# A change to a kernel

A Trainium2 kernel in Tile for eight cores. Each change is traced through the code before it is run; then its result is given, and at the end why.

## The inputs

From the reference program:

~~~python
kernel_name = 'mk_xattn_ffn_d1_seqx_r8_701e8e'
~~~

The reference program's inputs, by name, type and shape, before any split over the cores:

~~~text
x: bfloat16 [4, 256, 256]
ctx_2048: bfloat16 [4, 256, 256]
mask_BxS2_ff1: bfloat16 [4, 256]
L0_xattn_Wq: bfloat16 [256, 256]
L0_xattn_bq: bfloat16 [256]
L0_xattn_Wk: bfloat16 [256, 256]
L0_xattn_bk: bfloat16 [256]
L0_xattn_Wv: bfloat16 [256, 256]
L0_xattn_bv: bfloat16 [256]
L0_xattn_Wqf: bfloat16 [64, 16]
L0_xattn_Wkf: bfloat16 [64, 16]
L0_xattn_Wo: bfloat16 [256, 256]
L0_xattn_bo: bfloat16 [256]
L0_ffn_gate_w: bfloat16 [256, 8]
L0_ffn_w1: bfloat16 [8, 256, 1024]
L0_ffn_b1: bfloat16 [8, 1024]
L0_ffn_w2: bfloat16 [8, 1024, 256]
L0_ffn_b2: bfloat16 [8, 256]
L0_ffn_wd: bfloat16 [8, 256, 32]
L0_ffn_wu: bfloat16 [8, 32, 256]
L0_ffn_sw1: bfloat16 [256, 1024]
L0_ffn_sb1: bfloat16 [1024]
L0_ffn_sw2: bfloat16 [1024, 256]
L0_ffn_sb2: bfloat16 [256]
L0_ffn_swd: bfloat16 [256, 32]
L0_ffn_swu: bfloat16 [32, 256]
~~~

## The kernel

This version passes the check below.

~~~python
import numpy as np
import ml_dtypes
from concourse import mybir
from concourse.masks import make_identity
F32 = mybir.dt.float32
BF = mybir.dt.bfloat16
ALU = mybir.AluOpType
ACT = mybir.ActivationFunctionType
ALL = ("core_a", "core_b", "hbm")
PAIR = ("core_a", "core_b")
GROUPS = [list(range(8))]
CAP = 160
NS = 2 * CAP
NA = 128
NB = NS - NA
def input_shard_spec():
    spec = {
        "x": (PAIR, "hbm", None),
        "ctx_2048": (PAIR, None, None),
        "mask_BxS2_ff1": (PAIR, None),
    }
    for n in ("w1", "w2", "wd", "wu"):
        spec["L0_ffn_" + n] = (ALL, None, None)
    for n in ("b1", "b2"):
        spec["L0_ffn_" + n] = (ALL, None)
    return spec
def _const_b():
    p = np.arange(128)
    center = np.concatenate([np.eye(256) - 1.0 / 256, np.zeros((256, 1)), np.full((256, 1), 1.0 / 256)], axis=1)
    tri = (p[:, None] <= p[None, :]).astype(np.float64)
    pos = np.arange(CAP) + 1
    slot = np.concatenate([pos[:128], -pos[:128], pos[128:], -pos[128:]])
    iota = np.broadcast_to(slot[None, :], (128, NS))
    ipart = np.stack([slot[0:128], slot[128:256], np.tile(slot[256:320], 2)], axis=1)
    eps = np.zeros((128, 8, 17))
    hi = float(np.float32(1e-8).astype(ml_dtypes.bfloat16))
    eps[0, :, 16] = hi
    eps[1, :, 16] = 1e-8 - hi
    vcol = np.zeros((128, 1))
    root = float(np.sqrt(256 * 1e-5))
    vcol[0] = float(np.float32(root).astype(ml_dtypes.bfloat16))
    vcol[1] = root - vcol[0]
    return np.concatenate([center[0:128], center[128:256], tri, iota, eps.reshape(128, 136), ipart, vcol], axis=1).astype(ml_dtypes.bfloat16)
def kernel(tc, ins, outs):
    nc = tc.nc
    W = {k.replace("L0_xattn_", "").replace("L0_ffn_", ""): v for k, v in ins.items()}
    cb_d = nc.inline_tensor(_const_b(), name="cst_b")
    with tc.sbuf_pool(name="sb", bufs=1) as sb, tc.psum_pool(name="psp", bufs=8) as pp:
        def T(shape, dt, name):
            return sb.tile(shape, dt, name=name)
        comm = dict(
            every=T([128, 8, 256], BF, "every"),
            oh=T([128, 8, 2], BF, "oh"),
            slots=nc.dram_tensor("slot_rows", [8, 128], BF),
            yA=T([128, 8, 256], BF, "yAall"),
            yB=T([128, 8, 256], BF, "yBall"),
            yC=T([128, 9, 256], BF, "yCall"),
            ofull=T([128, 8, 256], BF, "ofull"),
        )
        ET = mybir.EngineType
        warm = T([128, 512], BF, "warm")
        nc.vector.memset(warm[:], 0.0)
        ident = T([128, 128], BF, "ident")
        eps = T([128, 1], F32, "eps")
        nc.gpsimd.memset(eps[:], 1e-5)
        scr = T([128, 2], F32, "scr")
        nc.scalar.activation(out=scr[:, 0:1], in_=eps[:], func=ACT.Sqrt)
        with (
            tc.collective(replica_groups=GROUPS, shared_outs=[v[:] for v in comm.values()], sems=11) as cc,
            tc.manual_schedule(engines={ET.PE, ET.Activation, ET.DVE, ET.Pool, ET.SP}),
        ):
            _body(tc, nc, ins, outs[0], W, cb_d, sb, pp, T, comm, cc, warm, eps, scr, ident)
def _body(tc, nc, ins, out, W, cb_d, sb, pp, T, comm, cc, warm, eps, scr, ident):
    every, oh, slots = comm["every"], comm["oh"], comm["slots"]
    yAall, yBall, yCall, ofull = comm["yA"], comm["yB"], comm["yC"], comm["ofull"]
    PE, DVE, SC, PL = nc.tensor, nc.vector, nc.scalar, nc.gpsimd
    def ps(name, dt=F32):
        return pp.tile([128, 512 if dt == F32 else 1024], dt, tag="ps", name=name)
    def bcast(sem, dst, src, **kw):
        cc.remote_dma_broadcast_einops(dst[:], src[:], remote_sem=cc.sems[sem], **kw)
        cc.wait_inc(cc.sems[sem], 16, acquire=[dst[:]])
    AG = dict(repeat="R p f -> S p R f")
    A2A = dict(rearrange="R p S f -> S p R f")
    cb = T([128, 516 + 128 + NS + 140], BF, "cb")
    ctx = T([128, 2, 256], BF, "ctx")
    x = T([128, 256], BF, "x")
    wk = T([128, 2, 256], BF, "wk")
    wq = T([128, 2, 256], BF, "wq")
    wv = T([128, 2, 256], BF, "wv")
    wo = T([128, 2, 256], BF, "wo")
    wf = T([64, 2, 16], BF, "wf")
    bk = T([128, 2], BF, "bk")
    bq = T([128, 2], BF, "bq")
    boc = T([128, 2], BF, "boc")
    msk = T([128, 2], BF, "msk")
    gw = T([128, 2, 8], BF, "gw")
    w1 = T([128, 2, 1024], BF, "w1")
    w2 = T([128, 8, 256], BF, "w2")
    b1 = T([128, 8], BF, "b1")
    b1z = T([128, 1024], BF, "b1z")
    sw1 = T([128, 2, 1024], BF, "sw1")
    sw2 = T([128, 8, 256], BF, "sw2")
    sb1 = T([128, 8], BF, "sb1")
    bvz = T([128, 256], BF, "bvz")
    wd = T([128, 2, 128], BF, "wd")
    wu = T([128, 256], BF, "wu")
    swd = T([128, 2, 128], BF, "swd")
    swu = T([128, 256], BF, "swu")
    Z = T([128, 2, 8, 128], BF, "Z")
    def two(a):
        return a.rearrange("(t p) d -> p t d", p=128)
    def half(a, w):
        return a[128 * w:128 * w + 128].rearrange("(t p) -> p t", p=64)
    def col(a):
        return a.rearrange("(t p) -> p t", p=128)
    ones3 = T([128, 192], BF, "ones3")
    ones = ones3[:, 0:128]
    make_identity(nc, ident[:])
    DVE.memset(Z[:], 0.0)
    DVE.memset(bvz[:], 0.0)
    hd = T([128, NS], BF, "hd")
    hsd = T([128, 128], BF, "hsd")
    for t in (b1z, swd, wd, swu, wu):
        DVE.memset(t[:], 0.0)
    DVE.memset(ones3[:], 1.0)
    ebase = T([128, 8], F32, "ebase")
    DVE.memset(ebase[:], float(np.e))
    for o, i in (
        (ctx[:], two(ins["ctx_2048"][0, :, :])),
        (wk[:], two(W["Wk"][:, :])),
        (wf[:, 0, :], W["Wkf"][:, :]),
        (wf[:, 1, :], W["Wqf"][:, :]),
        (x[:], ins["x"][0, :, :]),
        (wv[:], two(W["Wv"][:, :])),
        (wq[:], two(W["Wq"][:, :])),
        (cb[:], cb_d[:, :]),
        (wo[:], two(W["Wo"][:, :])),
        (bvz[0:1, :], W["bv"][:].unsqueeze(0)),
        (sw1[:], two(W["sw1"][:, :])),
    ):
        nc.sync.dma_start(out=o, in_=i)
    for o, i in (
        (bk[:], col(W["bk"][:])),
        (msk[:], col(ins["mask_BxS2_ff1"][0, :])),
        (bq[0:64], half(W["bq"], 0)),
        (bq[64:128], half(W["bq"], 1)),
        (boc[:], col(W["bo"][:])),
        (gw[:], two(W["gate_w"][:, :])),
    ):
        PL.dma_start(out=o, in_=i)
    msk32 = T([128, 2], F32, "msk32")
    PL.tensor_copy(out=msk32[:], in_=msk[:])
    vext = T([128, 2, 16, 17], BF, "vext")
    PL.tensor_copy(out=vext[:, :, :, 16], in_=msk[:].unsqueeze(2).to_broadcast([128, 2, 16]))
    id32 = T([128, 128], F32, "id32")
    sp = T([128, 16, 8], BF, "sp")
    PL.tensor_copy(out=id32[:], in_=ident[:])
    PL.memset(sp[:], 0.0)
    for t in (hd, hsd):
        PL.memset(t[:], 0.0)
        PL.memset(t[32:33, :], 1.0)
    for o, i in (
        (b1z[0:1, :], W["b1"][0, :].unsqueeze(0)),
        (sb1[:], col(W["sb1"][:])),
        (swd[:, :, 0:32], two(W["swd"][:, :])),
        (w1[:], two(W["w1"][0, :, :])),
        (wd[:, :, 0:32], two(W["wd"][0, :, :])),
        (b1[:], col(W["b1"][0, :])),
        (w2[:], two(W["w2"][0, :, :])),
        (wu[0:32, :], W["wu"][0, :, :]),
        (wu[32:33, :], W["b2"][0, :].unsqueeze(0)),
        (sw2[:], two(W["sw2"][:, :])),
        (swu[0:32, :], W["swu"][:, :]),
        (swu[32:33, :], W["sb2"][:].unsqueeze(0)),
    ):
        nc.sync.dma_start(out=o, in_=i)
    def fill(n, cols=512):
        wm = ps("warm_ps")
        for _ in range(n):
            PE.matmul(wm[:, 0:cols], lhsT=warm[:, 0:128], rhs=warm[:, 0:cols], start=True, stop=True)
    fill(4)
    cen = [cb[:, 0:258], cb[:, 258:516]]
    tri = cb[:, 516:644]
    iota = cb[:, 644:644 + NS]
    epsr = cb[:, 644 + NS:780 + NS]
    vcol = cb[:, 783 + NS:784 + NS]
    ipart = cb[:, 780 + NS:783 + NS]
    def zfill(k, cp):
        zf = Z[0:64, k].rearrange("p a b -> p (a b)")
        diag = zf[:, 0:1008].rearrange("p (a b) -> p a b", b=144)[:, :, 0:16]
        cp(out=diag, in_=wf[:, k, :].unsqueeze(1).to_broadcast([64, 7, 16]))
        cp(out=Z[0:64, k, 7, 112:128], in_=wf[:, k, :])
    def bd_mm(k):
        t = ps("bd_ps", BF)
        for h in range(8):
            c = (h % 4) * 128 + (h // 4) * 64 if k else h * 64
            PE.matmul(t[:, c:c + 64], lhsT=Z[:, k, h, :], rhs=ident[:, 0:64], is_transpose=True, start=True, stop=True)
        return t
    def relu(o, i, eng):
        if eng is SC:
            SC.activation(out=o, in_=i, func=ACT.Relu)
        else:
            DVE.tensor_scalar(out=o, in0=i, scalar1=0.0, scalar2=None, op0=ALU.max)
    def bias(o, i, b, eng):
        if eng is SC:
            SC.activation(out=o, in_=i, func=ACT.Identity, bias=b)
        else:
            DVE.tensor_scalar(out=o, in0=i, scalar1=b, scalar2=None, op0=ALU.add)
    def tp(w, name, heads=True):
        t = ps("tp_" + name, BF)
        for a in range(2):
            for b in range(2):
                o = t[:, b * 256:(b + 1) * 256]
                o = o.rearrange("p (t w x) -> p w t x", t=2, w=2)[:, a] if heads else o[:, a * 128:(a + 1) * 128]
                PE.transpose(o, w[:, a, b * 128:(b + 1) * 128], ident[:])
        return t
    def tpe(t, name):
        o = T([128, 2, 256], BF, "T_" + name)
        DVE.tensor_copy(out=o[:], in_=t[:, 0:512].rearrange("p (a b) -> p a b", a=2))
        return o
    zfill(0, SC.copy)
    tp_ctx = tp(ctx, "ctx", False)
    ctxT = tpe(tp_ctx, "ctx")
    tp_wk = tp(wk, "wk", False)
    wkT = T([128, 2, 256], BF, "T_wk")
    for o in range(2):
        DVE.tensor_copy(out=wkT[:, :, o * 128:o * 128 + 128], in_=tp_wk[:, 0:512].rearrange("p (a b) -> p a b", a=2)[:, :, o * 128:o * 128 + 128])
    zfill(1, SC.copy)
    bd0_ps = bd_mm(0)
    bdk = T([128, 512], BF, "bd0")
    SC.copy(out=bdk[:], in_=bd0_ps[:, 0:512])
    mv1 = T([128, 2], F32, "ln1_mv")
    st1 = T([128, 6], F32, "ln1_st")
    DVE.bn_stats(out=st1[:], in_=x[:])
    DVE.bn_aggr(out=mv1[:], in_=st1[:])
    kT = T([128, 2, 256], BF, "kT")
    for o in range(2):
        t = ps("kt")
        for i in range(2):
            PE.matmul(t[:, 0:256], lhsT=wkT[:, i, o * 128:(o + 1) * 128], rhs=ctxT[:, i, :], start=i == 0, stop=i == 1)
        bias(kT[:, o, :], t[:, 0:256], bk[:, o:o + 1], DVE if o else SC)
    sd1 = T([128, 1], F32, "ln1_sd")
    rs1 = T([128, 1], F32, "ln1_rs")
    SC.activation(out=sd1[:], in_=mv1[:, 1:2], func=ACT.Sqrt, bias=eps[:])
    tp_wv = tp(wv, "wv", False)
    DVE.reciprocal(out=rs1[:], in_=sd1[:])
    xn = T([128, 256], BF, "xn")
    DVE.tensor_scalar(out=xn[:], in0=x[:], scalar1=mv1[:, 0:1], scalar2=rs1[:], op0=ALU.subtract, op1=ALU.mult)
    wvT = tpe(tp_wv, "wv")
    kp = T([128, 2, 1024], BF, "kp")
    def keyfeat(n, g, eng):
        t = ps("kp_ps")
        PE.matmul(t[:, 0:512], lhsT=kT[:, g, n * 128:(n + 1) * 128], rhs=bdk[:], start=True, stop=True)
        relu(kp[:, n].rearrange("p (j w f) -> p w j f", w=2, f=64)[:, g], t[:].rearrange("p (j f) -> p j f", f=64), eng)
    keyfeat(0, 0, SC)
    keyfeat(1, 0, DVE)
    keyfeat(0, 1, SC)
    keyfeat(1, 1, SC)
    bd1_ps = bd_mm(1)
    tp_xn = ps("tp_xn", BF)
    for i in range(2):
        PE.transpose(tp_xn[:, i * 128:(i + 1) * 128], xn[:, i * 128:(i + 1) * 128], ident[:])
    tp_wq = tp(wq, "wq")
    xnT = T([128, 2, 128], BF, "T_xn")
    DVE.tensor_copy(out=xnT[:], in_=tp_xn[:, 0:256].rearrange("p (a b) -> p a b", a=2))
    wqT = tpe(tp_wq, "wq")
    for n in range(2):
        t = ps("v_ps")
        o = t[:, 0:256]
        PE.matmul(o, lhsT=ones, rhs=bvz[:], start=True, stop=False)
        for i in range(2):
            PE.matmul(o, lhsT=ctxT[:, i, n * 128:(n + 1) * 128], rhs=wvT[:, i, :], start=False, stop=i == 1)
        vo, vi = vext[:, n, :, 0:16].rearrange("p (j w) c -> p w j c", w=2), o.rearrange("p (w j c) -> p w j c", w=2, c=16)
        if n:
            DVE.tensor_scalar(out=vo, in0=vi, scalar1=msk[:, n:n + 1], scalar2=None, op0=ALU.mult)
        else:
            SC.activation(out=vo, in_=vi, func=ACT.Copy, scale=msk32[:, n:n + 1])
    bdq = T([128, 512], BF, "bd1")
    DVE.tensor_copy(out=bdq[:], in_=bd1_ps[:, 0:512])
    qT = T([128, 2, 128], BF, "qT")
    for o in range(2):
        t = ps("qt")
        for i in range(2):
            PE.matmul(t[:, 0:128], lhsT=wqT[:, i, o * 128:(o + 1) * 128], rhs=xnT[:, i, :], start=i == 0, stop=i == 1)
        bias(qT[:, o, :], t[:, 0:128], bq[:, o:o + 1], SC)
    qp = T([128, 8, 128], BF, "qp")
    def queryfeat(lo, hi, eng):
        t = ps("qp_ps")
        for p in range(lo, hi):
            PE.matmul(t[:, (p - lo) * 128:(p - lo + 1) * 128], lhsT=bdq[:, (p % 4) * 128:(p % 4 + 1) * 128], rhs=qT[:, p // 4, :], start=True, stop=True)
        relu(qp[:, lo:hi, :], t[:, 0:128 * (hi - lo)].rearrange("p (a b) -> p a b", b=128), eng)
    kv = [ps("kv0"), ps("kv1")]
    kvhi = T([128, 2, 136], BF, "kvhi")
    kvlo = T([128, 2, 136], BF, "kvlo")
    for b in range(2):
        for j in range(4):
            p = b * 4 + j
            for n in range(2):
                PE.matmul(kv[b][:, j * 34:(j + 1) * 34], lhsT=kp[:, n, p * 128:(p + 1) * 128], rhs=vext[:, n, 2 * p:2 * p + 2, :].rearrange("p a b -> p (a b)"), start=n == 0, stop=n == 1)
    for b in range(2):
        DVE.tensor_copy(out=kvhi[:, b, :], in_=kv[b][:, 0:136])
    for b in range(2):
        DVE.tensor_tensor(out=kvlo[:, b, :], in0=kv[b][:, 0:136], in1=kvhi[:, b, :], op=ALU.subtract)
    queryfeat(0, 4, SC)
    queryfeat(4, 6, DVE)
    queryfeat(6, 8, SC)
    t = ps("tp_xT", BF)
    for i in range(2):
        PE.transpose(t[:, i * 128:(i + 1) * 128], x[:, i * 128:(i + 1) * 128], ident[:])
    xT = T([128, 2, 128], BF, "T_xT")
    DVE.tensor_copy(out=xT[:], in_=t[:, 0:256].rearrange("p (a b) -> p a b", a=2))
    gwc_ps = ps("gwc_ps")
    for i in range(2):
        for o in range(2):
            PE.matmul(gwc_ps[:, i * 8:(i + 1) * 8], lhsT=cen[o][:, i * 128:(i + 1) * 128], rhs=gw[:, o, :], start=o == 0, stop=o == 1)
    gwhl = T([128, 2, 16], BF, "gwhl")
    gwv = gwc_ps[:, 0:16].rearrange("p (a b) -> p a b", a=2)
    woT = T([128, 2, 258], BF, "woTc")
    for g in range(2):
        t = ps("wo_ps")
        for o in range(2):
            PE.matmul(t[:, 0:258], lhsT=wo[:, o, g * 128:(g + 1) * 128], rhs=cen[o], start=o == 0, stop=o == 1)
        SC.copy(out=woT[:, g, :], in_=t[:, 0:258])
    DVE.tensor_copy(out=gwhl[:, :, 0:8], in_=gwv)
    DVE.tensor_tensor(out=gwhl[:, :, 8:16], in0=gwv, in1=gwhl[:, :, 0:8], op=ALU.subtract)
    nm = [ps("num_ps0"), ps("num_ps1")]
    for t in nm:
        PE.matmul(t[:, 0:136], lhsT=ones, rhs=epsr, start=True, stop=False)
    for kvx in (kvhi, kvlo):
        for b in range(2):
            for j in range(4):
                for hh in range(2):
                    p = b * 4 + j
                    rows = slice(64 * hh, 64 * hh + 64)
                    PE.matmul(nm[hh][:, p * 17:p * 17 + 17], lhsT=qp[rows, p, :], rhs=kvx[rows, b, j * 34 + hh * 17:j * 34 + hh * 17 + 17], start=False, stop=p == 7 and kvx is kvlo)
    g2_ps = ps("g2_ps")
    for i in range(2):
        for k in range(2):
            for o in range(2):
                PE.matmul(g2_ps[:, i * 8:(i + 1) * 8], lhsT=wo[:, o, i * 128:(i + 1) * 128], rhs=gwhl[:, o, k * 8:(k + 1) * 8], start=k + o == 0, stop=k + o == 2)
    g2 = T([128, 16], F32, "g2")
    SC.copy(out=g2[:], in_=g2_ps[:, 0:16])
    lg_ps = ps("lg_ps")
    x1_ps = ps("x1_ps")
    for i in range(2):
        PE.matmul(x1_ps[:, 0:258], lhsT=xT[:, i, :], rhs=cen[i], start=i == 0, stop=False)
        PE.matmul(x1_ps[:, 0:258], lhsT=boc[:, i:i + 1].to_broadcast([128, 128]), rhs=cen[i], start=False, stop=False)
    PE.matmul(x1_ps[:, 256:257], lhsT=ones, rhs=vcol, start=False, stop=False)
    def lg_early():
        for i in range(2):
            for k in range(2):
                PE.matmul(lg_ps[:, 0:8], lhsT=xT[:, i, :], rhs=gwhl[:, i, k * 8:(k + 1) * 8], start=i + k == 0, stop=False)
                PE.matmul(lg_ps[:, 0:8], lhsT=boc[:, i:i + 1].to_broadcast([128, 128]), rhs=gwhl[:, i, k * 8:(k + 1) * 8], start=False, stop=False)
    rden = T([128, 2, 8], F32, "rden")
    attn = T([128, 256], F32, "attn")
    attnv = attn[:].rearrange("p (h j c) -> p h j c", h=2, c=16)
    attnT = T([128, 2, 128], BF, "attnT")
    attnT32 = T([128, 2, 128], F32, "attnT32")
    for hh in range(2):
        nv = nm[hh][:, 0:136].rearrange("p (h c) -> p h c", c=17)
        DVE.reciprocal(out=rden[:, hh, :], in_=nv[:, :, 16])
    for hh in range(2):
        nv = nm[hh][:, 0:136].rearrange("p (h c) -> p h c", c=17)
        DVE.tensor_tensor(out=attnv[:, hh], in0=nv[:, :, 0:16], in1=rden[:, hh, :].unsqueeze(2).to_broadcast([128, 8, 16]), op=ALU.mult)
    at = []
    for g in range(2):
        t = ps("at_ps")
        PE.transpose(t[:, 0:128], attn[:, g * 128:(g + 1) * 128], id32[:])
        at.append(t)
    SC.copy(out=attnT[:, 0, :], in_=at[0][:, 0:128])
    DVE.tensor_copy(out=attnT[:, 1, :], in_=at[1][:, 0:128])
    SC.copy(out=attnT32[:, 0, :], in_=at[0][:, 0:128])
    DVE.tensor_copy(out=attnT32[:, 1, :], in_=at[1][:, 0:128])
    lg_early()
    for g in range(2):
        PE.matmul(x1_ps[:, 0:258], lhsT=attnT[:, g, :], rhs=woT[:, g, :], start=False, stop=g == 1)
    for i in range(2):
        PE.matmul(lg_ps[:, 0:8], lhsT=attnT32[:, i, :], rhs=g2[:, i * 8:(i + 1) * 8], start=False, stop=i == 1)
    sq = T([128, 257], BF, "sq")
    ssq = T([128, 1], F32, "ssq")
    SC.activation(out=sq[:], in_=x1_ps[:, 0:257], func=ACT.Square, accum_out=ssq[:])
    sd2 = T([128, 1], F32, "sd2")
    SC.activation(out=sd2[:], in_=ssq[:], func=ACT.Sqrt, scale=1.0 / 256)
    rs2 = T([128, 1], F32, "rs2")
    mx = T([128, 8], F32, "mx")
    DVE.max(out=mx[:], in_=lg_ps[:, 0:8])
    pay = T([128, 8, 2], BF, "pay")
    xn2 = T([128, 256], BF, "xn2")
    mcol = T([128, 1], F32, "mcol")
    DVE.tensor_copy(out=mcol[:], in_=x1_ps[:, 257:258])
    DVE.reciprocal(out=rs2[:], in_=sd2[:])
    DVE.tensor_tensor(out=pay[:], in0=lg_ps[:, 0:8].unsqueeze(2).to_broadcast([128, 8, 2]), in1=mx[:, 0:2].unsqueeze(1).to_broadcast([128, 8, 2]), op=ALU.is_equal)
    bcast(0, oh, pay, **A2A)
    for f in range(2):
        SC.activation(out=xn2[:, f * 128:f * 128 + 128], in_=x1_ps[:, f * 128:f * 128 + 128], func=ACT.Copy, scale=rs2[:])
    x1 = T([128, 256], F32, "x1")
    SC.activation(out=x1[:], in_=x1_ps[:, 0:256], func=ACT.Identity, bias=mcol[:])
    for f in range(2):
        cols = slice(f * 128, f * 128 + 128)
        cc.remote_dma_broadcast_einops(every[:, :, cols], xn2[:, cols], remote_sem=cc.sems[1 + 5 * f], **AG)
        cc.wait_inc(cc.sems[1 + 5 * f], 16, acquire=[every[:, :, cols]])
    SC.activation(out=scr[:, 1:2], in_=sd2[:], func=ACT.Gelu)
    dl = T([128, 8], F32, "dl")
    DVE.tensor_scalar(out=dl[:], in0=lg_ps[:, 0:8], scalar1=mx[:, 0:1], scalar2=rs2[:], op0=ALU.subtract, op1=ALU.mult)
    ex = T([128, 8], F32, "ex")
    sx = T([128, 1], F32, "sx")
    rsx = T([128, 1], F32, "rsx")
    PL.tensor_tensor(out=ex[:], in0=ebase[:], in1=dl[:], op=ALU.pow)
    GR = [(0, NA, 4), (NA, NB, 2)]
    hps = {}
    def prefill(gi, q):
        o, n, grp = GR[gi]
        t = hps[gi, q] = ps("h_ps")
        for j in range(grp):
            i = q * grp + j
            PE.matmul(t[:, j * n:(j + 1) * n], lhsT=b1z[:, i * 128:(i + 1) * 128], rhs=ones3[:, 0:n], start=j == 0, stop=False)
    prefill(0, 0)
    prefill(0, 1)
    fill(1)
    xn2T = T([128, 2, 128], BF, "T_xn2")
    for i in range(2):
        t = ps("tp_xn2", BF)
        PE.transpose(t[:, 0:128], xn2[:, i * 128:(i + 1) * 128], ident[:])
        DVE.tensor_copy(out=xn2T[:, i, :], in_=t[:, 0:128])
        if i == 0:
            fill(1, 256)
    hs = T([128, 8, 128], BF, "hs")
    hs_ps = {}
    def up_mm(q, js):
        if q not in hs_ps:
            hs_ps[q] = ps("hs_ps")
        for c in range(2):
            for j in js:
                i = q * 4 + j
                PE.matmul(hs_ps[q][:, j * 128:(j + 1) * 128], lhsT=sw1[:, c, i * 128:(i + 1) * 128], rhs=xn2T[:, c, :], start=c + j == 0, stop=c + j == 4)
    def up_act(q, js=range(4)):
        for j in js:
            i = q * 4 + j
            SC.activation(out=hs[:, i, :], in_=hs_ps[q][:, j * 128:(j + 1) * 128], func=ACT.Gelu, bias=sb1[:, i:i + 1])
    cum_ps = ps("cum_ps")
    ohf = oh[:].rearrange("p r k -> p (r k)")
    PE.matmul(cum_ps[:, 0:16], lhsT=tri, rhs=ohf, start=True, stop=False)
    for d in range(1, 8):
        PE.matmul(cum_ps[:, 2 * d:16], lhsT=ones, rhs=ohf[:, 0:16 - 2 * d], start=False, stop=d == 7)
    cumv = cum_ps[:, 0:16].rearrange("p (r k) -> p r k", k=2)
    wc = T([128, 8, 2], F32, "wcum")
    DVE.tensor_tensor(out=wc[:], in0=cumv, in1=oh[:], op=ALU.mult)
    s2 = T([128, 8, 1], F32, "s2")
    DVE.tensor_tensor(out=s2[:, :, 0], in0=wc[:, :, 0], in1=wc[:, :, 1], op=ALU.subtract)
    up_mm(0, range(4))
    up_act(0)
    up_mm(1, range(4))
    up_act(1, range(2))
    PM = T([128, 8, NS], BF, "PM")
    xd = T([128, 2, NS], BF, "xd")
    sp_ps = ps("sp_ps", BF)
    spT = T([16, 128], BF, "spT")
    p_d = nc.dram_tensor("p_rows", [8, 128], BF)
    spb = T([128, 2, 8, 128], BF, "spb")
    def rows_out():
        nc.sync.dma_start(out=p_d[:, :], in_=spT[8:16, :])
        cc.remote_dma_broadcast_einops(slots[:, :], spT[0:8, :], remote_sem=cc.sems[2], rearrange="R S f -> S R f")
        cc.wait_inc(cc.sems[2], 16, acquire=[slots[:, :]])
        for k, d in enumerate((slots, p_d)):
            nc.sync.dma_start(out=spb[:, k].rearrange("p e t -> p (e t)"), in_=d[:, :].rearrange("k t -> (k t)").unsqueeze(0).to_broadcast([128, 1024]))
    BLK = (1, 0, 2, 3, 4, 5, 6, 7)
    xd_ps = [ps("xd_ps0"), ps("xd_ps1")]
    def dispatch(f, rs):
        for i in rs:
            r = BLK[i]
            n = NS if r else 256
            PE.matmul(xd_ps[f][:, 0:n], lhsT=every[:, r, f * 128:(f + 1) * 128], rhs=PM[:, r, 0:n], start=i == 0, stop=i == 7)
    hsd_ps = ps("hsd_ps")
    for c in range(2):
        PE.matmul(hsd_ps[:, 0:128], lhsT=swd[:, c, :], rhs=xn2T[:, c, :], start=c == 0, stop=c == 1)
    for r in BLK:
        n = NS if r else 256
        DVE.tensor_scalar(out=PM[:, r, 0:n], in0=iota[:, 0:n], scalar1=s2[:, r, :], scalar2=None, op0=ALU.is_equal)
        if r == 3:
            DVE.tensor_copy(out=sp[:, 0, :], in_=s2[:, :, 0])
            DVE.reduce_sum(out=sx[:], in_=ex[:], axis=mybir.AxisListType.X)
        if r == 4:
            DVE.reciprocal(out=rsx[:], in_=sx[:])
        if r == 5:
            DVE.tensor_scalar(out=sp[:, 1, :], in0=ex[:], scalar1=rsx[:], scalar2=5.0, op0=ALU.mult, op1=ALU.mult)
    dispatch(0, range(4))
    dispatch(1, range(2))
    dispatch(0, range(4, 6))
    dispatch(1, range(2, 3))
    PE.transpose(sp_ps[:, 0:128], sp[:].rearrange("p k e -> p (k e)"), ident[:])
    DVE.tensor_copy(out=spT[:], in_=sp_ps[0:16, 0:128])
    up_act(1, range(2, 4))
    rows_out()
    dispatch(0, range(6, 7))
    dispatch(0, range(7, 8))
    dispatch(1, range(3, 4))
    dispatch(1, range(4, 8))
    SC.copy(out=xd[:, 0, :], in_=xd_ps[0][:, 0:NS])
    SC.activation(out=hsd[0:32, :], in_=hsd_ps[0:32, 0:128], func=ACT.Gelu)
    DVE.tensor_copy(out=xd[:, 1, 0:NA], in_=xd_ps[1][:, 0:NA])
    DVE.tensor_copy(out=xd[:, 1, NA:NS], in_=xd_ps[1][:, NA:NS])
    x1sw = T([128, 256], F32, "x1sw")
    half_of = [slice(0, 64), slice(64, 128)]
    c_ps = {}
    ALLC, LOC, HIC = slice(0, 256), slice(0, 128), slice(128, 256)
    ACCS = {"h0": (0, 0, ALLC), "h0x": (0, 1, ALLC), "h1a": (1, 1, LOC), "h1b": (1, 1, HIC), "h1bx": (1, 0, HIC)}
    def shared_down():
        for a in ACCS:
            c_ps[a] = ps("c_ps")
        for i in range(9):
            for a in ("h0", "h1a", "h1b"):
                h, w, cols = ACCS[a]
                PE.matmul(c_ps[a][half_of[w], cols], lhsT=hs[:, i, half_of[h]] if i < 8 else hsd[:, half_of[h]], rhs=(sw2[:, i] if i < 8 else swu)[:, cols], start=i == 0, stop=False)
    PT = []
    for k in range(3):
        d = T([128, 8 if k < 2 else 4, 128], BF, "PT%d" % k)
        PT.append(d)
    spbv = spb[:].rearrange("p k (e two) t -> p k two e t", two=2)
    for w in range(2):
        SC.copy(out=x1sw[half_of[w]], in_=x1[half_of[1 - w]])
    def retmat(k, lo, hi):
        if k < 2:
            e = slice(lo, hi)
            DVE.scalar_tensor_tensor(out=PT[k][:, e], in0=spb[:, 0, e], scalar=ipart[:, k:k + 1], in1=spb[:, 1, e], op0=ALU.is_equal, op1=ALU.mult)
        else:
            for c in range(lo, hi):
                w, h = c % 2, c // 2
                p, t = slice(64 * w, 64 * w + 64), slice(64 * h, 64 * h + 64)
                DVE.scalar_tensor_tensor(out=PT[2][p, :, t], in0=spbv[p, 0, w, :, t], scalar=ipart[p, 2:3], in1=spbv[p, 1, w, :, t], op0=ALU.is_equal, op1=ALU.mult)
    hsb = [T([128, 8, NA], BF, "hA"), T([128, 8, NB], BF, "hB")]
    def up_half(gi, q, c):
        o, n, grp = GR[gi]
        for j in range(grp):
            i = q * grp + j
            PE.matmul(hps[gi, q][:, j * n:(j + 1) * n], lhsT=w1[:, c, i * 128:(i + 1) * 128], rhs=xd[:, c, o:o + n], start=False, stop=j == grp - 1 and c == 1)
        if c:
            SC.activation(out=hsb[gi][:, q * grp:(q + 1) * grp, :], in_=hps[gi, q][:, 0:grp * n].rearrange("p (a b) -> p a b", a=grp), func=ACT.Gelu)
    def up(gi, q):
        o, n, grp = GR[gi]
        t = ps("h_ps")
        for j in range(grp):
            i = q * grp + j
            for c in range(2):
                PE.matmul(t[:, j * n:(j + 1) * n], lhsT=w1[:, c, i * 128:(i + 1) * 128], rhs=xd[:, c, o:o + n], start=c == 0, stop=c == 1)
        for j in range(grp):
            i = q * grp + j
            SC.activation(out=hsb[gi][:, i, :], in_=t[:, j * n:(j + 1) * n], func=ACT.Gelu, bias=b1[:, i:i + 1])
    def down(name):
        gi = int(name != "A")
        if name == "C":
            t = ps("y_ps")
            for i in range(4):
                for w in range(2):
                    PE.matmul(t[64 * w:64 * w + 64, 0:256], lhsT=hsb[1][:, 4 * w + i, 128:192], rhs=w2[:, 4 * w + i, :], start=i == 0, stop=i == 3 and w == 1)
            PE.matmul(t[0:64, 0:256], lhsT=hd[:, 256:320], rhs=wu[:], start=False, stop=True)
            ya = T([128, 256], F32, "yCa")
            y = T([128, 256], BF, "yC")
            SC.copy(out=ya[64:128, :], in_=t[0:64, 0:256])
            DVE.tensor_tensor(out=y[64:128, :], in0=t[64:128, 0:256], in1=ya[64:128, :], op=ALU.add)
            ys[name] = y[64:128, :]
            return
        so = lo = 0
        t = ps("y_ps")
        PE.matmul(t[:, 0:256], lhsT=hd[:, GR[gi][0] + so:GR[gi][0] + so + 128], rhs=wu[:], start=True, stop=False)
        for i in range(8):
            PE.matmul(t[:, 0:256], lhsT=hsb[gi][:, i, so:so + 128], rhs=w2[:, i, :], start=False, stop=i == 7)
        y = T([128, 256], BF, "y" + name)
        for f in range(2):
            (DVE.tensor_copy if name == "A" else SC.copy)(out=y[:, f * 128:f * 128 + 128], in_=t[:, f * 128:f * 128 + 128])
        ys[name] = y[lo:128, :]
    ys = {}
    def send():
        for arm in tc.SwitchCoreId([mybir.EngineType.Pool], n=128):
            odd = arm.logical % 2
            for sem, dst, src in ((3, yAall, ys["A"]), (4, yBall, ys["B"])):
                for f in range(2):
                    cols = slice(f * 128, f * 128 + 128)
                    cc.remote_dma_broadcast_einops(dst[:, :, cols], src[:, cols], remote_sem=cc.sems[sem], **AG)
                cc.wait_inc(cc.sems[sem], 32, acquire=[dst[:]])
            cc.remote_dma_broadcast_einops(yCall[64 * odd:64 * odd + 64, 1 - odd:9 - odd, :], ys["C"], remote_sem=cc.sems[5], **AG)
            cc.wait_inc(cc.sems[5], 16, acquire=[yCall[:]])
    for c in range(2):
        for q in range(2):
            up_half(0, q, c)
    hd_ps = ps("hd_ps")
    for c in range(2):
        PE.matmul(hd_ps[:, 0:NS], lhsT=wd[:, c, :], rhs=xd[:, c, :], start=c == 0, stop=c == 1)
    SC.activation(out=hd[0:32, :], in_=hd_ps[0:32, 0:NS], func=ACT.Gelu)
    for q in range(3):
        up(1, q)
    down("A")
    up(1, 3)
    retmat(0, 0, 8)
    retmat(1, 0, 8)
    down("B")
    down("C")
    retmat(2, 0, 4)
    shared_down()
    send()
    tmp = T([128, 256], F32, "ctmp")
    fin = T([128, 256], BF, "fin")
    srcs = (yAall[:], yBall[:], yCall[:, 1:9:2, :])
    ov = out[:, :, :].flatten().rearrange("(r p f) -> p r f", r=8, p=128)
    half_of = [slice(0, 64), slice(64, 128)]
    def run(acc, k, lo, hi):
        return [(acc, k, e) for e in range(lo, hi)]
    queue = [
        run("h0", 0, 0, 4) + run("h1bx", 0, 0, 8) + run("h0", 1, 0, 4) + run("h1bx", 1, 0, 2) + run("h0", 2, 0, 4) + run("h1bx", 1, 2, 6),
        run("h0x", 0, 4, 8) + run("h1a", 0, 0, 8) + run("h0x", 1, 4, 8) + run("h1b", 1, 6, 8) + run("h1a", 1, 0, 8) + run("h1a", 2, 0, 4) + run("h1b", 2, 0, 4),
    ]
    left = {a: sum(q[0] == a for qs in queue for q in qs) for a in ACCS}
    begun = {"h0", "h1a", "h1b"}
    def combine(acc, k, e):
        h, w, cols = ACCS[acc]
        left[acc] -= 1
        rows, out_rows = half_of[w], half_of[h]
        PE.matmul(c_ps[acc][rows, cols], lhsT=PT[k][:, e, out_rows], rhs=srcs[k][:, e, cols], start=acc not in begun, stop=not left[acc])
        begun.add(acc)
        if left[acc]:
            return
        if w != h:
            o, add = tmp[out_rows, cols], x1sw[rows, cols]
        else:
            o, add = fin[out_rows, cols], (x1 if acc == "h1a" else tmp)[out_rows, cols]
        DVE.scalar_tensor_tensor(out=o, in0=c_ps[acc][rows, cols], scalar=0.2, in1=add, op0=ALU.mult, op1=ALU.add)
    spent = [2, 0]
    while queue[0] or queue[1]:
        w = 0 if queue[0] and (not queue[1] or spent[0] <= spent[1]) else 1
        job = queue[w].pop(0)
        spent[w] += 2 if ACCS[job[0]][2] is ALLC else 1
        combine(*job)
    lo = 0
    for j, n in enumerate((32, 32, 36, 28)):
        rows = slice(lo, lo + n)
        lo += n
        cc.remote_dma_broadcast_einops(ofull[rows], fin[rows], remote_sem=cc.sems[7 + j], **AG)
        cc.wait_inc(cc.sems[7 + j], 16, acquire=[ofull[rows]])
        nc.sync.dma_start(out=ov[rows], in_=ofull[rows])
~~~

## The check

Each version is built for the chip and then run in the instruction-level simulator with its race detector on. The run must end, and the outputs must be finite and agree with the reference within bounds. A version can fail by a data race, a semaphore race, a deadlock, NaN or inf, wrong values, a read of memory that it has not written, or a refusal by the build. The simulator fills memory that was never written with NaN and refuses most reads of bytes that still belong to an earlier tile. Tile gives a tile its slot at its first write; tiles of one tag take their slots in the order in which the code first writes them, while other ready work may be reordered; a deadlock over slots is found when the kernel is built. The race detector takes semaphore waits and drains, with what follows from them, as order. Queue order serves between TensorE's matmuls and transposes, except in the row-tile case below; on another engine it does not order a compute instruction's write after an earlier compute instruction's read, whatever the distance. It also counts as data races, when nothing orders them, two engines on one PSUM bank and 32-partition quadrant, reads included; two matmuls from different row tiles of one tiling mode into one bank and quadrant; and two Pool instructions in which different Q7 cores both read or both write the same 16 partitions, the cores being counted from each operand's start partition. A wait on an engine's compute instruction covers its earlier compute instructions. Most reads of SBUF or PSUM bytes last written under another tensor's name are refused, padding included.

## Change 1, to the kernel above

~~~diff
--- before.py
+++ after.py
@@ -605,8 +605,8 @@
     def run(acc, k, lo, hi):
         return [(acc, k, e) for e in range(lo, hi)]
     queue = [
-        run("h0", 0, 0, 4) + run("h1bx", 0, 0, 8) + run("h0", 1, 0, 4) + run("h1bx", 1, 0, 2) + run("h0", 2, 0, 4) + run("h1bx", 1, 2, 6),
-        run("h0x", 0, 4, 8) + run("h1a", 0, 0, 8) + run("h0x", 1, 4, 8) + run("h1b", 1, 6, 8) + run("h1a", 1, 0, 8) + run("h1a", 2, 0, 4) + run("h1b", 2, 0, 4),
+        run("h0", 0, 0, 4) + run("h1bx", 0, 0, 8) + run("h0", 1, 0, 4) + run("h0", 2, 0, 4) + run("h1bx", 1, 0, 6),
+        run("h0x", 0, 4, 8) + run("h1a", 0, 0, 8) + run("h0x", 1, 4, 8) + run("h1b", 1, 6, 8) + run("h1a", 1, 0, 8) + run("h1b", 2, 0, 4) + run("h1a", 2, 0, 4),
     ]
     left = {a: sum(q[0] == a for qs in queue for q in qs) for a in ACCS}
     begun = {"h0", "h1a", "h1b"}
@@ -616,8 +616,9 @@
         rows, out_rows = half_of[w], half_of[h]
         PE.matmul(c_ps[acc][rows, cols], lhsT=PT[k][:, e, out_rows], rhs=srcs[k][:, e, cols], start=acc not in begun, stop=not left[acc])
         begun.add(acc)
-        if left[acc]:
-            return
+    def collect(acc):
+        h, w, cols = ACCS[acc]
+        rows, out_rows = half_of[w], half_of[h]
         if w != h:
             o, add = tmp[out_rows, cols], x1sw[rows, cols]
         else:
@@ -629,6 +630,8 @@
         job = queue[w].pop(0)
         spent[w] += 2 if ACCS[job[0]][2] is ALLC else 1
         combine(*job)
+    for acc in ("h0x", "h0", "h1bx", "h1a", "h1b"):
+        collect(acc)
     lo = 0
     for j, n in enumerate((32, 32, 36, 28)):
         rows = slice(lo, lo + n)
~~~

### Trace

1. Hunks in order.
 - Hunk 1 reorders `queue`: row 0 puts `run("h0", 2, 0, 4)` ahead of a merged `run("h1bx", 1, 0, 6)`; row 1 swaps the k=2 runs of h1a and h1b. It touches the `c_ps` banks, `PT` and `srcs`.
 - Hunk 2 removes `if left[acc]: return` and moves the DVE `scalar_tensor_tensor` into `collect(acc)`. It touches `c_ps`, `tmp`, `x1sw`, `x1`, `fin`.
 - Hunk 3 calls `collect` after the loop for h0x, h0, h1bx, h1a, h1b.
 No new tile, semaphore or tag.

2. Does the reordered queue still add every term once? Destination half 0 takes h0 (k0 0..3, k1 0..3, k2 0..3) and h0x (k0 4..7, k1 4..7): 8+8+4 = 20. h1a has 8+8+4 = 20. The high columns of half 1 take h1bx k0 0..7 and k1 0..5 (14), and h1b k1 6..7 and k2 0..3 (6): 20. The old h1bx pieces 0..2 and 2..6 cover the same six, so no term is lost or doubled.

3. Loop by hand. `spent = [2, 0]`, so row 1 goes first: h0x k0 e4 gives [2,2]. Row 0 wins the tie: h0 e0, [4,2]. Then h0x e5 [4,4], h0 e1 [6,4], and so on to h0 e3 at [10,8]. Middle: h1a k0 e0 and e1 give [10,10], then h1bx k0 e0 gives [11,10]. Row 0 costs 24+14 and ends at 40; row 1 costs 16+20+6 = 42. The last jobs are h1bx k1 near its end and h1a k2. Both lists empty, and the loop ends.

4. Flags: `left[acc] -= 1` stays in `combine`, before `stop=not left[acc]`; each accumulator gets stop on its own last matmul. `start=acc not in begun` is true only for the first h0x and first h1bx; h0, h1a and h1b were started in `shared_down`. Could one start wipe another's bits? The Trainium PSUM page says a first matmul clears bits over one bank and the quadrants written; each key has its own `ps("c_ps")`, one full bank, so the five groups never share one.

5. Could the early k=2 jobs deadlock PE? h0 k2 reads `yCall[:, 1:9:2, :]`, which needs the sems[5] wait at the end of `send()`. All sends are issued before the loop, and none depends on a combine matmul or on `fin`. PE may stall there with h1bx k1 behind it, but the arrival does not need h1bx. That costs time only.

6. PSUM slots: five c_ps tiles are held until the collects. Later lines call no `ps(...)`, so no eighth-slot wait can arise from the longer life.

7. Order inside the collects. h0x has h=0, w=1: it reads c_ps rows 64:128, adds `x1sw[64:128]`, writes `tmp[0:64, 0:256]`. h0 then reads `tmp[0:64]` and writes `fin[0:64]`. h1bx has h=1, w=0: reads rows 0:64, adds `x1sw[0:64, 128:256]`, writes `tmp[64:128, 128:256]`. h1a adds `x1[64:128, 0:128]` into `fin[64:128, 0:128]`. h1b reads `tmp[64:128, 128:256]` and writes the other fin columns. Each tmp read follows its writer; `tmp[64:128, 0:128]` is never read. All of `fin` is written.

8. Back-to-back h0x then h0 is a same-engine read-after-write on DVE. The Trainium VectorE page warns that the drain does not make this safe without a semaphore. Is it ordered here? No critical section surrounds it, and Tile tracks the RAW on `tmp` and generates the wait; `manual_schedule` fixes only the engines' order by its printed use.

9. Bank collision: does DVE read a bank PE still writes? The collects follow every matmul in the trace, and each depends on its accumulator's last matmul. While DVE reads h0x, PE may still be writing h1a, in a different bank.

10. Operands: one PSUM input, one SBUF input, as the instruction took them before; x1sw or tmp starts at 0 or 64, and there is never a pair of SBUF tensor inputs. Python scope: `collect` redefines h, w, cols, rows, out_rows; `combine` keeps its own copies for the matmul. No undefined name.

11. Tail: the four broadcasts cover rows 0..31, 32..63, 64..99, 100..127 = 128, and read `fin` after the collects. sems 7..10 keep one increment of 16 and one wait each. `ofull` has no earlier user on a receiving core, so a slow core is not overwritten.

12. Forecast: no fault found. The riskiest new access is h0's read of `tmp[0:64]` directly behind h0x's write, closed by the collect order and the dependency Tile records on `tmp`. The sums are the same terms.

Verdict before the run: it passes the check (chance of passing: 95 in 100).

### Result

The version passed the check.

## Why change 1 passed

A near version read memory that it had not written, or went out of bounds:

~~~text
concourse.bass_interp.WorkerFailure: Worker process crashed during simulation: 2 (exit code 1), 3 (exit code 1), 4 (exit code 1), 5 (exit code 1), 6 (exit code 1), 7 (exit code 1), 8 (exit code 1)
Worker 2 raised RuntimeError: Attempt to read data for sbuf tensor ctmp_1763 (id: 107) accessed memory that's uninitialized
(The other workers' errors are in this exception's `raised`, and on stderr.)
~~~

From that version to this one:

~~~diff
--- before.py
+++ after.py
@@ -617,6 +617,7 @@
         PE.matmul(c_ps[acc][rows, cols], lhsT=PT[k][:, e, out_rows], rhs=srcs[k][:, e, cols], start=acc not in begun, stop=not left[acc])
         begun.add(acc)
-        if left[acc]:
-            return
+    def collect(acc):
+        h, w, cols = ACCS[acc]
+        rows, out_rows = half_of[w], half_of[h]
         if w != h:
             o, add = tmp[out_rows, cols], x1sw[rows, cols]
@@ -630,4 +631,6 @@
         spent[w] += 2 if ACCS[job[0]][2] is ALLC else 1
         combine(*job)
+    for acc in ("h0x", "h0", "h1bx", "h1a", "h1b"):
+        collect(acc)
     lo = 0
     for j, n in enumerate((32, 32, 36, 28)):
~~~

The easiest place to break is the order of the adds through `tmp`. h1bx writes `tmp[64:128, 128:256]` and h1b reads it; h0x writes `tmp[0:64]` and h0 reads it. The line that keeps this right is `for acc in ("h0x", "h0", "h1bx", "h1a", "h1b"):`, which traces each writer before its reader; Tile then orders the pair on DVE.

The near version has the reordered queue but still finishes an accumulator inside `combine`, after `if left[acc]:` / `return`. There the queue decides the order. Row 1 issues h1b's last job when `spent[1]` is 37, so `spent[0]` is 38 by then. Row 0 issues h1bx's last job only at 39. So h1b's add is traced first and reads the part of `tmp` that h1bx has not written.

The message names `ctmp`, which is `tmp`, and uninitialized memory; it does not name the instruction. Counting excludes the other pair: h0x ends at 22 in row 1 and h0 at 32 in row 0. Only the finishes of h0 and h1b read `tmp`, so the reader is h1b.

In the kernel before change 1, h1b's last job comes at 41 and h1bx's at 39, so the inline form was safe there. That memory must be written before it is read is the check's rule; the order that breaks it is counted from the code, and the message reports the breach.

The trace in hindsight. Step 7 decided it: it walks the collects in order and finds a writer before each read of `tmp`. Steps 2 and 3 recount correctly: 20 terms for each destination part, and final costs of 40 and 42. Step 8 rests partly on a guess about what `manual_schedule` fixes; the pass shows that the `tmp` dependency is ordered in the simulator, and does not settle the chip. The trace did not say that the new queue alone would break the old inline finish, which the near run shows. The pass also settles, for the simulator, the doubts about banks in step 9 and about deadlock in step 5.

To carry over. When a work queue is reordered and accumulators pass a partial result through a shared tile, check that each accumulator's finishing write is traced before the finish that reads it, or that the finishes are moved into a fixed order after the queue that traces each writer before its reader.
